# A change to a kernel

A Trainium2 kernel in raw Bass. Each change is traced through the code before it is run; then its result is given, and at the end why.

## The inputs

From the reference program:

~~~python
kernel_name = 'mk_dlrm_tower_d1_rec_r8_c8d416'
~~~

The reference program's inputs, by name, type and shape:

~~~text
dense_ctx: float32 [512, 16]
ids: int32 [512, 39]
tbl_0: float32 [1000, 16]
tbl_1: float32 [1250, 16]
tbl_2: float32 [125000, 16]
tbl_3: float32 [1250, 16]
tbl_4: float32 [1000, 16]
tbl_5: float32 [1250, 16]
tbl_6: float32 [1250, 16]
tbl_7: float32 [125000, 16]
tbl_8: float32 [1250, 16]
tbl_9: float32 [125000, 16]
tbl_10: float32 [125000, 16]
tbl_11: float32 [125000, 16]
tbl_12: float32 [12500, 16]
tbl_13: float32 [1000, 16]
tbl_14: float32 [125000, 16]
tbl_15: float32 [125000, 16]
tbl_16: float32 [12500, 16]
tbl_17: float32 [1000, 16]
tbl_18: float32 [1250, 16]
tbl_19: float32 [125000, 16]
tbl_20: float32 [1250, 16]
tbl_21: float32 [125000, 16]
tbl_22: float32 [12500, 16]
tbl_23: float32 [1250, 16]
tbl_24: float32 [12500, 16]
tbl_25: float32 [125000, 16]
tbl_26: float32 [1000, 16]
tbl_27: float32 [1000, 16]
tbl_28: float32 [1250, 16]
tbl_29: float32 [1000, 16]
tbl_30: float32 [1250, 16]
tbl_31: float32 [12500, 16]
tbl_32: float32 [1000, 16]
tbl_33: float32 [1250, 16]
tbl_34: float32 [1000, 16]
tbl_35: float32 [125000, 16]
tbl_36: float32 [1000, 16]
tbl_37: float32 [1000, 16]
tbl_38: float32 [125000, 16]
W_top1: float32 [400, 512]
b_top1: float32 [512]
W_top2: float32 [512, 256]
b_top2: float32 [256]
W_top3: float32 [256, 1]
L0_rec_W0: float32 [128, 1521]
L0_rec_b0: float32 [128]
L0_rec_W1: float32 [128, 4992]
L0_rec_b1: float32 [128]
L0_rec_W2: float32 [128, 4992]
L0_rec_b2: float32 [128]
~~~

## The kernel

This version passes the check below. Parts that the changes do not touch are left out, as marked.

~~~python
import itertools
from contextlib import ExitStack
import concourse.bass as bass
from concourse import mybir
ALU = mybir.AluOpType
ACT = mybir.ActivationFunctionType
AX_X = mybir.AxisListType.X
AX_XY = mybir.AxisListType.XY
F32 = mybir.dt.float32
F32R = mybir.dt.float32r
I32 = mybir.dt.int32
P = 128
B = 512
F = 39
D = 16
H = 128
TB = P // D
TILES = B // TB
QT = 4
QB = QT * TB
QN = QT * P
QUADS = TILES // QT
SHIFTS = (F + 1) // 2
SPC = 3
CHUNKS = -(-SHIFTS // SPC)
REP = SPC * F
XROWS = REP + CHUNKS - 1
FPG = P // QB
GATHERS = -(-F // FPG)
DG = 4
DI = D // DG
SIZES = [4, 4, 4, 4, 4, 4, 4, 4, 3, 4]
FIRST = [sum(SIZES[:g]) for g in range(len(SIZES))]
GROUPS = len(SIZES)
YBANKS = 5
KIND = "AADAADAADA"
DVE_GROUPS = [g for g in range(GROUPS) if KIND[g] == "D"]
ACT_GROUPS = [g for g in range(GROUPS) if KIND[g] == "A"]
DVE_STEPS = sum(SIZES[g] for g in DVE_GROUPS)
DVE_DONE = {g: sum(SIZES[x] for x in DVE_GROUPS if x <= g) for g in DVE_GROUPS}
ACT_STEPS = len(ACT_GROUPS)
SLOT = [4, 0, 6, 2, 8, 11, 13]
ADDED = [(0, 1), (2, 3)]
EARLY = slice(4, 10)
LATE = [slice(10, 16), slice(11, 17)]
ACCS = [10, 16]
BIASED = 15
PAIRS = 17
REDUCTIONS = 2
class Plan:
    def __init__(self, multiplied, ahead, summed, repeated, turned, kept, gathers, spread=1):
        self.multiplied, self.ahead, self.summed = multiplied, ahead, summed
        self.repeated, self.turned, self.kept, self.gathers = repeated, turned, kept, gathers
        self.spread = spread
STEADY = Plan(multiplied={(0, 0): [2], (0, 1): [3], (1, 0): [4], (1, 1): [5], (2, 0): [6]}, ahead={(3, 1): [0, 1]},
              summed={(0, 2): 0, (0, 5): 1, (0, 8): 2, (1, 1): 3, (1, 8): 4, (2, 8): 5, (3, 2): 6},
              repeated=(1, 1), turned=(2, 4), kept=(2, 6),
              gathers={(0, 1): 2, (1, 1): 2, (2, 1): 4, (3, 0): 1, (3, 1): 1})
PLANS = [
    Plan(multiplied={(1, 1): [0], (2, 0): [1], (2, 1): [2, 3, 4, 5], (3, 0): [6]}, ahead={},
         summed={(2, 1): 0, (2, 4): 1, (2, 7): 2, (3, 0): 3, (3, 2): 4, (3, 4): 5, (3, 6): 6},
         repeated=(3, 1), turned=(3, 8), kept=(3, 9), spread=2,
         gathers={(0, 1): 4, (1, 0): 1, (1, 1): 1, (3, 1): 4}),
    Plan(multiplied={(0, 0): [0], (0, 1): [1, 2], (1, 0): [3], (1, 1): [4], (2, 0): [5], (2, 1): [6]}, ahead={(3, 1): [0, 1]},
         summed={(0, 8): 0, (1, 1): 1, (1, 4): 2, (1, 7): 3, (2, 2): 4, (2, 7): 5, (3, 2): 6},
         repeated=(2, 1), turned=(2, 9), kept=(3, 0),
         gathers={(0, 1): 4, (1, 1): 3, (2, 1): 2, (3, 0): 1, (3, 1): 1}),
    Plan(multiplied={(0, 0): [2], (0, 1): [3], (1, 0): [4], (1, 1): [5], (2, 0): [6]}, ahead={(3, 1): [0, 1]},
         summed={(0, 2): 0, (0, 5): 1, (0, 8): 2, (1, 1): 3, (1, 8): 4, (2, 8): 5, (3, 2): 6},
         repeated=(2, 0), turned=(2, 6), kept=(2, 7),
         gathers={(0, 1): 3, (1, 1): 3, (2, 1): 4, (3, 0): 1, (3, 1): 2}),
] + [STEADY] * (QUADS - 3)
GATHERED_BEFORE = 6
FIRST_SUMMED_AFTER = {2: [0], 3: [1], 4: [2], 5: [3], 6: [4], 7: [5, 6]}
SECOND_TURNED_AFTER, SECOND_KEPT_AFTER = 3, 4
SUM_D_AFTER = 6
MLP_AFTER = {(0, 3): (0, 0), (1, 3): (1, 0), (2, 3): (0, 1), (3, 3): (1, 1)}
TURNS = ([("w2", g) for g in range(GROUPS)] + [("w1", g) for g in range(4)] + [("w0", 0), ("w0", 1)]
         + [("w1", g) for g in range(4, GROUPS)] + [("dense", 0)])
SPLIT_TURNS = [n for n, (what, g) in enumerate(TURNS) if what == "w1"]
W0_PARTS = 3
W2_PARTS = GROUPS // 2
SYM = F + CHUNKS - 1
def wait(engine, semaphore, value):
    if value > 0:
        engine.wait_ge(semaphore, value)
def gather_rows(g):
    return QB * min(FPG, F - FPG * g)
def laid_through(q):
    return 16 * FPG * DG * q
def chunk_rows(c):
    return F * sum(c + CHUNKS * a < SHIFTS for a in range(SPC))
def build(nc, dense_ctx, ids, bases, table, W_top1, b_top1, W_top2, b_top2, W_top3, W0, b0, W1, b1, W2, b2, out):
# ... lines 94 to 96 left out
    C = dense_ctx.shape[1]
    MC1, MC2 = M1 // P, M2 // P
    w2t_dram = nc.dram_tensor("w2t_dram", (P, F * H), F32, kind="Internal").ap()
    with ExitStack() as ctx:
        def sb(name, shape, dt=F32):
            return ctx.enter_context(nc.sbuf_tensor(name, shape, dt))
        def sem(name):
            return ctx.enter_context(nc.semaphore(name))
        ps_y = ctx.enter_context(nc.psum_tensor("ps_y", [P, YBANKS, 512], F32))
        ps_x1 = ctx.enter_context(nc.psum_tensor("ps_x1", [P, 512], F32))
        ps_tr = ctx.enter_context(nc.psum_tensor("ps_tr", [P, 512], F32))
        ps_g = ctx.enter_context(nc.psum_tensor("ps_g", [P, 512], F32))
# ... lines 109 to 123 left out
        index = sb("index", [P, 2, GATHERS], I32)
        rows = sb("rows", [P, 2, GATHERS, D])
        emb_room = sb("emb_room", [P, 2048])
        apart = emb_room[:, 0:XROWS * D].rearrange("p (f d) -> p f d", d=D)
        packed = emb_room[:, 0:XROWS * DI].rearrange("p (f d) -> p f d", d=DI)
        ident = sb("ident", [P, P])
        mask = sb("mask", [P, TB])
# ... lines 131 to 134 left out
        prod = sb("prod", [P, PAIRS, H, 2])
# ... lines 136 to 151 left out
        flat_g = g_all[:].rearrange("p j b -> p (j b)")
        w1_in = flat_g[:, 0:F * H]
        w2_in = flat_g[:, F * H:2 * F * H]
# ... lines 155 to 158 left out
        sym_at = dense_at + B // P * C
        sym = flat_g[:, sym_at:sym_at + SYM * F]
        pick = flat_g[:, sym_at + SYM * F:sym_at + SYM * F + REP]
        fold = flat_g[:, sym_at + SYM * F + REP:sym_at + SYM * F + REP + QB]
        h1 = g_all
        h2 = g_all[:, MC1:MC1 + MC2, :]
        gathered = [sem("gathered_0"), sem("gathered_1")]
# ... lines 166 to 168 left out
        w2_ld = [sem(f"w2_ld_{n}") for n in range(W2_PARTS)]
        dense_ld = sem("dense_ld")
        ident_zero, ident_made = sem("ident_zero"), sem("ident_made")
        mask_made = sem("mask_made")
        sym_made, sym_padded, w0_summed = sem("sym_made"), sem("sym_padded"), sem("w0_summed")
        pick_made, fold_made = sem("pick_made"), sem("fold_made")
        apart_zero, apart_dve, apart_act = sem("apart_zero"), sem("apart_dve"), sem("apart_act")
        first_x0, first_xa_moved, first_xa = sem("first_x0"), sem("first_xa_moved"), sem("first_xa")
        first_moved, first_z = sem("first_moved"), sem("first_z")
        first_summed, first_x1_hi, first_x1_lo = sem("first_summed"), sem("first_x1_hi"), sem("first_x1_lo")
# ... lines 179 to 183 left out
        laid_out = sem("laid_out")
        emb_made = sem("emb_made")
        emb_turned, x0_made = sem("emb_turned"), sem("x0_made")
# ... lines 187 to 192 left out
        xt_turned, xt_made, bd_made = sem("xt_turned"), sem("xt_made"), sem("bd_made")
        y_made = sem("y_made")
        dve_step, act_step, pool_step = sem("dve_step"), sem("act_step"), sem("pool_step")
# ... lines 196 to 204 left out
        def share_rest(queue, a):
            at = -CHUNKS * a % F
            queue.dma_start(xa[F * a:F * (a + 1), P:], x0[at:at + F, 0, P:]).then_inc(first_shared, 16)
        def cut_rest(queue, c):
            n = chunk_rows(c)
            queue.dma_start(bz[0:n, c, P:], x0[c:c + n, 0, P:]).then_inc(first_window[c], 16)
        def set_apart(copy, f):
            n = len(range(f, F, FPG))
            src = rows[QB * f:QB * (f + 1), 0, 0:n, :]
            dst = apart[QB * f:QB * (f + 1), 0:REP, :].rearrange("p (a f) d -> p a f d", f=F)[:, :, f:F:FPG, :]
            return copy(dst, src[:, None, :, :].broadcast_to([QB, SPC, n, D]))
        @block.sync
        def _(sp):
            def lay_out(q):
                wait(sp, gathered[q % 2], 16 * GATHERS * (q // 2 + 1))
                wait(sp, emb_turned, q)
                for f in range(FPG):
                    n = len(range(f, F, FPG))
                    src = rows[QB * f:QB * (f + 1), q % 2, 0:n, :]
                    for e in range(DG):
                        sp.dma_start(packed[QB * e:QB * (e + 1), f:F:FPG, :],
                                     src[:, :, DI * e:DI * (e + 1)]).then_inc(laid_out, 16)
            def share_rows(q, landed):
                wait(sp, z_made, CHUNKS * q)
                for a in range(SPC):
                    at = -CHUNKS * a % F
                    sp.dma_start(xa[F * a:F * (a + 1), :], x0[at:at + F, q % 2, :]).then_inc(landed, 16)
            def cut_window(q, c, landed):
                wait(sp, z_used, CHUNKS * (q - 1) + c + 1)
                n = chunk_rows(c)
                sp.dma_start(bz[0:n, c, :], x0[c:c + n, q % 2, :]).then_inc(landed, 16)
            sp.dma_start(ids_all[:], ids).then_inc(ids_ld, 16)
            for n in range(W2_PARTS):
                cols = slice(FIRST[2 * n] * H, (FIRST[2 * n + 1] + SIZES[2 * n + 1]) * H)
                sp.dma_start(w2_in[:, cols], W2[:, cols]).then_inc(w2_ld[n], 16)
            sp.dma_start(dense_in, dense_ctx.rearrange("(c p) d -> p c d", p=P)).then_inc(dense_ld, 16)
            for dst, src in ((b0_col[:], b0), (b2_col[:], b2)):
                sp.dma_start(dst, src.rearrange("(c p) -> p c", p=P),
                             allow_slow_non_contiguous=True).then_inc(small_ld, 16)
            sp.dma_start(b1_row[:], b1.rearrange("(a h) -> a h", a=1).broadcast_to([P, H])).then_inc(small_ld, 16)
            for g in range(GROUPS):
                cols = slice(FIRST[g] * H, (FIRST[g] + SIZES[g]) * H)
                sp.dma_start(w1_in[:, cols], W1[:, cols]).then_inc(w1_ld[g], 16)
            sp.wait_ge(x0_made, 1)
            for a in range(SPC):
                share_rest(sp, a)
            for c in range(1, CHUNKS, 2):
                cut_rest(sp, c)
            lay_out(1)
            sp.wait_ge(prep_act, len(TURNS))
            sp.dma_start(w2t_dram, w2_out).then_inc(w2_saved, 16)
            for q in range(1, QUADS):
# ... lines 257 to 280 left out
        @block.gpsimd
        def _(pool):
            def make_index(q):
                wait(pool, laid_out, laid_through(q - 2) if q > 1 else 0)
                if q == 2:
                    pool.wait_ge(apart_dve, 1)
                    pool.wait_ge(apart_act, 1)
                nc.gpsimd.tensor_tensor(index[:, q % 2, :], ids_all[:, q * GATHERS:(q + 1) * GATHERS], base[:],
                                        ALU.add).then_inc(index_made, 1)
                wait(pool, index_made, q + 1)
            def gather(q, g):
                n = gather_rows(g)
                pool.indirect_dma_start(
                    out=rows[0:n, q % 2, g, :], out_offset=None, in_=table,
                    in_offset=bass.IndirectOffsetOnAxis(ap=index[0:n, q % 2, g:g + 1], axis=0),
                ).then_inc(gathered[q % 2], 16)
            def repeat_rows(q):
                wait(pool, laid_out, laid_through(q))
                n, last = F * DI, (XROWS - REP) * DI
                nc.gpsimd.tensor_copy(emb_room[:, n:SPC * n].rearrange("p (r n) -> p r n", n=n),
                                      emb_room[:, None, 0:n].broadcast_to([P, SPC - 1, n]))
                nc.gpsimd.tensor_copy(emb_room[:, SPC * n:SPC * n + last], emb_room[:, 0:last]).then_inc(emb_made, 1)
            def multiply(q, c):
                if c == 0:
                    wait(pool, shared[q % 2], 16 * SPC * ((q + 1) // 2))
                    wait(pool, z_used, CHUNKS * (q - 1) + 1)
                if c == 1:
                    wait(pool, cut[q % 2], 16 * (CHUNKS - 1) * ((q + 1) // 2))
                r = chunk_rows(c)
                window = bz[0:r, c, :] if c else x0[0:r, q % 2, :]
                nc.gpsimd.tensor_tensor(bz[0:r, c, :], window, xa[0:r, :], ALU.mult).then_inc(z_made, 1)
            def add_groups(T, n):
                a, b = ADDED[n]
                wait(pool, act_step, ACT_STEPS * T + b + 1)
                nc.gpsimd.tensor_tensor(prod[:, SLOT[a]:SLOT[a] + 2], prod[:, SLOT[a]:SLOT[a] + 2],
                                        prod[:, SLOT[b]:SLOT[b] + 2], ALU.add).then_inc(pool_step, 1)
            nc.gpsimd.memset(ident[:], 0.0).then_inc(ident_zero, 1)
            pool.wait_ge(ident_zero, 1)
            nc.gpsimd.affine_select(out=ident[:], in_=ident[:], compare_op=ALU.not_equal, fill=1.0, base=0,
                                    pattern=[[-1, P]], channel_multiplier=1).then_inc(ident_made, 1)
            pool.wait_ge(ids_ld, 32)
            for q in range(2):
                make_index(q)
                for g in range(GATHERS):
                    gather(q, g)
            further = iter([(q, g) for q in range(2, QUADS) for g in range(GATHERS)])
            def between(q, ti, part):
                plan = PLANS[q]
                if q + 1 < QUADS:
                    for c in plan.multiplied.get((ti, part), ()):
                        multiply(q + 1, c)
                if q + 2 < QUADS:
                    if (ti, part) == plan.repeated:
                        repeat_rows(q + 2)
                    for c in plan.ahead.get((ti, part), ()):
                        multiply(q + 2, c)
                for n, g in itertools.islice(further, plan.gathers.get((ti, part), 0)):
                    if g == 0:
                        make_index(n)
                    gather(n, g)
                if (q, ti, part) == (0, 0, 1):
                    repeat_rows(1)
            make_index(2)
            for n, g in itertools.islice(further, GATHERED_BEFORE):
                gather(n, g)
            for T in range(TILES):
                for part in range(2):
                    add_groups(T, part)
                    between(T // QT, T % QT, part)
        @block.scalar
        def _(act):
# ... lines 352 to 356 left out
            def keep_x0(q):
                wait(act, z_made, CHUNKS * (q - 1))
                wait(act, emb_turned, q + 1)
                dst = x0[0:XROWS, q % 2, :].rearrange("p (t d b) -> p d t b", d=D, b=TB)
                src = ps_tr[0:XROWS].rearrange("p (d t b) -> p d t b", d=D, b=TB)
                nc.scalar.copy(dst, src).then_inc(x0_made, 1)
            def keep_xt(q):
                wait(act, dve_step, DVE_STEPS * QT * (q - 1))
                wait(act, xt_turned, q + 1)
                src = ps_tr[:, 0:QT * (F + 1)].rearrange("p (t j) -> p t j", t=QT)[:, :, 0:F]
                nc.scalar.copy(xt[:, q % 2], src).then_inc(xt_made, 1)
            def keep_x1(q):
                wait(act, y_made, GROUPS * QT * (q - 1))
                wait(act, z_used, CHUNKS * (q + 1))
                nc.scalar.activation(x1_hi[:, q % 2, :], ps_x1[:], ACT.Identity,
                                     bias=b0_col[:, 0:1]).then_inc(x1_hi_made, 1)
            def keep_turn(n):
                act.wait_ge(prep_tr, n + 1)
                bank = ps_y[:, n % YBANKS, :]
                what, g = TURNS[n]
                if what in ("w1", "w2"):
                    cols = slice(FIRST[g] * H, (FIRST[g] + SIZES[g]) * H)
                    dst, src = (w1_hi if what == "w1" else w2_out)[:, cols], bank[:, 0:SIZES[g] * H]
                elif what == "w0":
                    c = 4 * g
                    full = [x for x in range(c, min(c + 4, CHUNKS)) if chunk_rows(x) == REP]
                    if c + 4 >= CHUNKS:
                        r = chunk_rows(CHUNKS - 1)
                        nc.scalar.copy(w0t[0:r, CHUNKS - 1, :], bank[0:r, len(full) * H:(len(full) + 1) * H])
                    dst = w0t[0:REP, c:c + len(full), :]
                    src = bank[0:REP, 0:len(full) * H].rearrange("p (c h) -> p c h", h=H)
                else:
                    dst, src = dense_t[:], bank[0:C, :]
                nc.scalar.copy(dst, src).then_inc(prep_act, 1)
            for n in range(len(TURNS)):
                keep_turn(n)
            act.wait_ge(gathered[0], 16 * GATHERS)
            act.wait_ge(apart_zero, 1)
            for f in range(FPG // 2, FPG):
                ins = set_apart(nc.scalar.copy, f)
            ins.then_inc(apart_act, 1)
            act.wait_ge(emb_turned, 1)
            first = x0[0:XROWS, 0, 0:P].rearrange("p (d b) -> p d b", b=TB)
            rest = x0[0:XROWS, 0, P:].rearrange("p (t d b) -> p d t b", d=D, b=TB)
            turned = ps_tr[0:XROWS].rearrange("p (d t b) -> p d t b", d=D, b=TB)
            nc.scalar.copy(first, turned[:, :, 0, :]).then_inc(first_x0, 1)
            act.wait_ge(first_xa_moved, 1)
            nc.scalar.copy(xa[0:REP, 0:P], ps_g[0:REP, 0:P]).then_inc(first_xa, 1)
# ... lines 405 to 415 left out
            def keep_rest_x1():
                act.wait_ge(z_used, CHUNKS)
                nc.scalar.activation(x1_hi[:, 0, P:], ps_x1[:, P:], ACT.Identity,
                                     bias=b0_col[:, 0:1]).then_inc(x1_hi_made, 1)
            def scale(T, g):
                k = ACT_GROUPS.index(g)
                q, ti = T // QT, T % QT
                wait(act, reduced, REDUCTIONS * (T - 1) + (1 if k < 5 else 2))
                wait(act, y_made, GROUPS * T + g + 1)
                for m in range(SIZES[g]):
                    ins = nc.scalar.activation(prod[:, SLOT[k] + m // 2, :, m % 2], ps_y[:, g % YBANKS, m * H:(m + 1) * H],
                                               ACT.Copy, scale=xt[:, q % 2, ti, FIRST[g] + m:FIRST[g] + m + 1])
                ins.then_inc(act_step, 1)
            def keep_g(T):
                if T == 0:
                    act.wait_ge(w2_saved, 16)
                wait(act, g_summed, T + 1)
                src = ps_g[:, 0:(F + 1) * TB].rearrange("p (j b) -> p j b", b=TB)
                nc.scalar.copy(g_all[:, :, T * TB:(T + 1) * TB], src).then_inc(g_kept, 1)
            for T in range(TILES):
                q, ti = T // QT, T % QT
                if ti == 0:
                    act.wait_ge(xt_made, q + 1)
                for g in ACT_GROUPS:
                    scale(T, g)
                    if g == 6 and ti == PLANS[q].spread and q + 1 < QUADS:
                        keep_xt(q + 1)
                    if g == (4 if q > 0 else 6) and ti == 3 and q + 1 < QUADS:
                        keep_x1(q + 1)
                    if (T, g) == (0, 7):
                        keep_rest_x1()
                    if (T, g) == (1, SECOND_KEPT_AFTER):
                        keep_x0(1)
                    if q + 2 < QUADS and (ti, g) == PLANS[q].kept:
                        keep_x0(q + 2)
                    if g == 7 and T > 0:
                        keep_g(T - 1)
            keep_g(TILES - 1)
            act.wait_ge(bsum_made, 1)
            act.wait_ge(r3_summed, 1)
            nc.scalar.activation(r3, ps_r3, ACT.Identity, bias=b02_sum[:, 1:2]).then_inc(r3_made, 1)
# ... lines 457 to 465 left out
        def _(dve):
# ... lines 467 to 473 left out
            for a in range(SPC):
                at = -CHUNKS * a % F
                ins = nc.vector.tensor_copy(pick[:, F * a:F * (a + 1)], ident[:, at:at + F])
            ins.then_inc(pick_made, 1)
            nc.vector.tensor_reduce(fold[:], ident[:].rearrange("p (m c) -> p c m", c=QB), AX_X,
                                    ALU.add).then_inc(fold_made, 1)
            nc.vector.memset(emb_room[:, 0:XROWS * D], 0.0).then_inc(apart_zero, 1)
            dve.wait_ge(w0_ld, 16 * W0_PARTS)
            nc.vector.tensor_tensor(sym[:, 0:F * F].rearrange("p (u v) -> p u v", v=F),
                                    w0_in[:].rearrange("p (u v) -> p u v", v=F),
                                    w0_in[:].rearrange("p (v u) -> p u v", u=F), ALU.add).then_inc(sym_made, 1)
            dve.wait_ge(sym_made, 1)
            nc.vector.tensor_copy(sym[:, F * F:SYM * F], sym[:, 0:(SYM - F) * F]).then_inc(sym_padded, 1)
            dve.wait_ge(sym_padded, 1)
            def pair_sums(c, a, j, n):
                u = (j - CHUNKS * a) % F
                chunks = sum(x + CHUNKS * a < SHIFTS for x in range(CHUNKS)) - c
                dst = w0_sym[:, 0:CHUNKS * REP].rearrange("p (c r) -> p c r", r=REP)[:, c:c + chunks, F * a + j:F * a + j + n]
                at = F * (j + c) + u
                return nc.vector.tensor_copy(dst, sym_rows(at, chunks, n))
            def sym_rows(at, chunks, n):
                src = sym[:, at:at + 1]
                return bass.AP(src.tensor, src.offset, [list(src.ap[0]), [F, chunks], [F + 1, n]])
# ... lines 497 to 502 left out
            def spread(q):
                wait(dve, g_summed, QT * (q - 1))
                wait(dve, xt_made, q + 1)
                src = ps_tr[:, 0:QT * (F + 1)].rearrange("p (t j) -> p t j", t=QT)[:, :, 0:F]
                nc.vector.tensor_tensor(bd[:, q % 2, :, 0:F, :],
                                        src[:, :, :, None].broadcast_to([P, QT, F, TB]),
                                        mask[:, None, None, :].broadcast_to([P, QT, F, TB]),
                                        ALU.mult).then_inc(bd_made, 1)
            def split_x1(q):
                dve.wait_ge(x1_hi_made, q + 1)
                nc.vector.scalar_tensor_tensor(out=x1_lo[:, q % 2, :], in0=ps_x1[:], scalar=b0_col[:, 0:1],
                                               in1=x1_hi[:, q % 2, :], op0=ALU.add,
                                               op1=ALU.subtract).then_inc(x1_lo_made, 1)
            def sum_x1(q):
                nc.vector.tensor_reduce(r1[:, QB * q:QB * (q + 1)].rearrange("p (t b) -> p t b", b=TB),
                                        ps_x1[:].rearrange("p (t d b) -> p t b d", d=D, b=TB), AX_X,
                                        ALU.add).then_inc(r1_made, 1)
            for n in SPLIT_TURNS:
# ... lines 521 to 523 left out
                nc.vector.tensor_tensor(w1_lo[:, cols], ps_y[:, n % YBANKS, 0:SIZES[g] * H], w1_hi[:, cols],
                                        ALU.subtract).then_inc(prep_dve, 1)
            dve.wait_ge(gathered[0], 16 * GATHERS)
            dve.wait_ge(apart_zero, 1)
            for f in range(FPG // 2):
                set_apart(nc.vector.tensor_copy, f)
            for f in range(FPG):
                n = len(range(f, XROWS - REP, FPG))
                ins = nc.vector.tensor_copy(apart[QB * f:QB * (f + 1), REP + f:XROWS:FPG, :],
                                            rows[QB * f:QB * (f + 1), 0, 0:n, :])
            ins.then_inc(apart_dve, 1)
            dve.wait_ge(first_x0, 1)
            dve.wait_ge(first_xa, 1)
            nc.vector.tensor_tensor(bz[0:REP, 0, 0:P], x0[0:REP, 0, 0:P], xa[0:REP, 0:P], ALU.mult).then_inc(first_z, 1)
            for n in range(CHUNKS // 2):
                dve.wait_ge(first_moved, n + 1)
# ... lines 540 to 553 left out
            def split_rest_x1():
                dve.wait_ge(x1_hi_made, 1)
                nc.vector.scalar_tensor_tensor(out=x1_lo[:, 0, P:], in0=ps_x1[:, P:], scalar=b0_col[:, 0:1],
                                               in1=x1_hi[:, 0, P:], op0=ALU.add,
                                               op1=ALU.subtract).then_inc(x1_lo_made, 1)
            for c in range(3):
                multiply_rest(c)
            def scale_and_sum(T, g):
                q, ti = T // QT, T % QT
                dve.wait_ge(y_made, GROUPS * T + g + 1)
                for m in range(SIZES[g]):
                    done = DVE_DONE[g] - SIZES[g] + m
                    a = prod[:, ACCS[T % 2], :, done % 2]
                    y = ps_y[:, g % YBANKS, m * H:(m + 1) * H]
                    x = xt[:, q % 2, ti, FIRST[g] + m:FIRST[g] + m + 1]
                    wait(dve, dve_step, DVE_STEPS * T + done - 1)
                    if done < 2:
                        ins = nc.vector.tensor_scalar(a, y, x, None, ALU.mult)
                    else:
                        ins = nc.vector.scalar_tensor_tensor(out=a, in0=y, scalar=x, in1=a, op0=ALU.mult, op1=ALU.add)
                    ins.then_inc(dve_step, 1)
            def reduce_early(T):
                dve.wait_ge(act_step, ACT_STEPS * T + 5)
                dve.wait_ge(pool_step, len(ADDED) * (T + 1))
                wait(dve, reduced, REDUCTIONS * T)
                nc.vector.tensor_reduce(prod[:, BIASED, :, 0], prod[:, EARLY].rearrange("p n h l -> p h n l"), AX_XY,
                                        ALU.add).then_inc(reduced, 1)
            def reduce_late(T):
                dve.wait_ge(act_step, ACT_STEPS * (T + 1))
                dve.wait_ge(dve_step, DVE_STEPS * (T + 1))
                dve.wait_ge(reduced, REDUCTIONS * T + 1)
                wait(dve, g_summed, T - 1)
                nc.vector.tensor_reduce(x2[:, T % 2, :], prod[:, LATE[T % 2]].rearrange("p n h l -> p h n l"), AX_XY,
                                        ALU.add).then_inc(reduced, 1)
# ... lines 588 to 590 left out
            for T in range(TILES):
# ... lines 592 to 610 left out
                    split_rest_x1()
                    sum_x1(0)
                scale_and_sum(T, DVE_GROUPS[2])
                if ti == PLANS[q].spread and q + 1 < QUADS:
                    spread(q + 1)
                if T == TILES - QT:
                    dve.wait_ge(bsum_made, 1)
                    dve.wait_ge(r1_made, QUADS)
                    nc.vector.tensor_scalar(r1[:], r1[:], b02_sum[:, 0:1], None, ALU.add).then_inc(r1_done, 1)
            reduce_late(TILES - 1)
        @block.tensor
        def _(pe):
            def turn_first_rows():
                pe.wait_ge(apart_act, 1)
                pe.wait_ge(apart_dve, 1)
                pe.wait_ge(fold_made, 1)
                for d in range(D):
                    ins = nc.tensor.matmul(ps_tr[0:XROWS, d * QB:(d + 1) * QB], apart[:, :, d], fold[:],
                                           start=True, stop=True)
                ins.then_inc(emb_turned, 1)
            def turn_rows(q):
                pe.wait_ge(emb_made, q)
                pe.wait_ge(bd_made, q)
                for d in range(DI):
                    ins = nc.tensor.transpose(ps_tr[0:XROWS, d * P:(d + 1) * P], packed[:, :, d], ident[:])
                ins.then_inc(emb_turned, 1)
            def turn_x(q):
                pe.wait_ge(x0_made, q + 1)
                for t in range(QT):
                    ins = nc.tensor.transpose(ps_tr[:, t * (F + 1):t * (F + 1) + F],
                                              x0[0:F, q % 2, t * P:(t + 1) * P], ident[0:F, 0:F])
                ins.then_inc(xt_turned, 1)
            def layer0(q, c):
                r = chunk_rows(c)
                if c == 0:
                    wait(pe, x1_lo_made, q)
                    wait(pe, r1_made, q)
                pe.wait_ge(z_made, CHUNKS * q + c + 1)
                nc.tensor.matmul(ps_x1[:], w0t[0:r, c, :], bz[0:r, c, :], start=c == 0,
                                 stop=c == CHUNKS - 1).then_inc(z_used, 1)
            def turn_prep(n):
                if n >= YBANKS:
                    pe.wait_ge(prep_act, n - YBANKS + 1)
                    if n - YBANKS in SPLIT_TURNS:
                        pe.wait_ge(prep_dve, SPLIT_TURNS.index(n - YBANKS) + 1)
                bank = ps_y[:, n % YBANKS, :]
                what, g = TURNS[n]
                if what in ("w1", "w2"):
                    pe.wait_ge(w1_ld[g] if what == "w1" else w2_ld[g // 2], 16)
                if what in ("w1", "w2"):
                    src = w1_in if what == "w1" else w2_in
                    for m in range(SIZES[g]):
                        j = FIRST[g] + m
                        ins = nc.tensor.transpose(bank[:, m * H:(m + 1) * H], src[:, j * H:(j + 1) * H], ident[:])
                elif what == "w0":
                    pe.wait_ge(w0_summed, 1)
                    for c in range(4 * g, min(4 * g + 4, CHUNKS)):
                        r = chunk_rows(c)
                        ins = nc.tensor.transpose(bank[0:r, (c - 4 * g) * H:(c - 4 * g + 1) * H],
                                                  w0_sym[:, c * REP:c * REP + r], ident[:])
                else:
                    pe.wait_ge(dense_ld, 16)
                    for c in range(B // P):
                        ins = nc.tensor.transpose(bank[0:C, c * P:(c + 1) * P], dense_in[:, c, :], ident[:])
                ins.then_inc(prep_tr, 1)
            pe.wait_ge(ident_made, 1)
            for n in range(len(TURNS)):
                turn_prep(n)
            turn_first_rows()
            pe.wait_ge(prep_act, len(TURNS))
            pe.wait_ge(prep_dve, len(SPLIT_TURNS))
            pe.wait_ge(pick_made, 1)
            pe.wait_ge(first_x0, 1)
            first = x0[0:XROWS, 0, 0:P]
# ... lines 685 to 700 left out
            def sum_rest(c):
                pe.wait_ge(z_made, c + 1)
                r = chunk_rows(c)
                nc.tensor.matmul(ps_x1[:, P:], w0t[0:r, c, :], bz[0:r, c, P:], start=c == 0,
                                 stop=c == CHUNKS - 1).then_inc(z_used, 1)
            def layer1(T, g):
                h, ti = T // QT % 2, T % QT
                n = slice(ti * P, (ti + 1) * P)
                before, t = (g - YBANKS, T) if g >= YBANKS else (g + YBANKS, T - 1)
                if KIND[before] == "D":
                    wait(pe, dve_step, DVE_STEPS * t + DVE_DONE[before])
                else:
                    wait(pe, act_step, ACT_STEPS * t + ACT_GROUPS.index(before) + 1)
                cols = slice(FIRST[g] * H, (FIRST[g] + SIZES[g]) * H)
                y = ps_y[:, g % YBANKS, 0:SIZES[g] * H]
                hi, lo = x1_hi[:, h, n], x1_lo[:, h, n]
                nc.tensor.matmul(y, hi, w1_hi[:, cols], start=True, stop=False)
                nc.tensor.matmul(y, hi, w1_lo[:, cols], start=False, stop=False)
                nc.tensor.matmul(y, lo, w1_hi[:, cols], start=False, stop=True).then_inc(y_made, 1)
            def known_mlp1(m, part):
                if (m, part) == (0, 0):
                    pe.wait_ge(late_mlp, 16 * 6)
                    pe.wait_ge(bd_made, QUADS)
                    pe.wait_ge(x1_lo_made, QUADS)
                    pe.wait_ge(r1_made, QUADS)
                if (m, part) == (0, 1):
                    pe.wait_ge(r1_done, 1)
                w, z = (wt1[0:C, 3, m * P:(m + 1) * P], dense_t[:]) if part == 0 else (wt1[:, 0, m * P:(m + 1) * P], r1[:])
                nc.tensor.matmul(ps_h1[m], w, z, start=part == 0, stop=False)
            def sum_d(T):
                pe.wait_ge(reduced, REDUCTIONS * (T + 1))
                pe.wait_ge(bd_made, T // QT + 1)
                wait(pe, g_kept, T)
                nc.tensor.matmul(ps_g[:, 0:(F + 1) * TB], x2[:, T % 2, :],
                                 bd[:, T // QT % 2, T % QT].rearrange("p j b -> p (j b)"),
                                 start=True, stop=True).then_inc(g_summed, 1)
            for T in range(TILES):
# ... lines 738 to 742 left out
                    pe.wait_ge(x1_lo_made, q + 1)
                for g in range(GROUPS):
                    layer1(T, g)
                    if nxt and (ti, g) == (PLANS[q].spread, 4):
                        turn_x(q + 1)
                    if g == SUM_D_AFTER and T > 0:
                        sum_d(T - 1)
                    if T == 0:
                        for c in FIRST_SUMMED_AFTER.get(g, ()):
                            sum_rest(c)
                    if (T, g) == (1, SECOND_TURNED_AFTER):
                        turn_rows(1)
                    if q + 2 < QUADS and (ti, g) == PLANS[q].turned:
                        turn_rows(q + 2)
                    if nxt and (ti, g) in PLANS[q].summed:
                        layer0(q + 1, PLANS[q].summed[ti, g])
                    if not nxt and (ti, g) in MLP_AFTER:
                        known_mlp1(*MLP_AFTER[ti, g])
            for m in range(2, MC1):
# ... lines 762 to 793 left out
_TABLES = [f"tbl_{f}" for f in range(F)]
_REST = ["W_top1", "b_top1", "W_top2", "b_top2", "W_top3", "L0_rec_W0", "L0_rec_b0", "L0_rec_W1", "L0_rec_b1",
         "L0_rec_W2", "L0_rec_b2"]
def kernel(**inputs):
# ... lines 798 to 810 left out
    laid_out = {"ids": ids, "bases": bases.reshape(P, GATHERS), "table": table, "dense_ctx": inputs["dense_ctx"]}
    laid_out.update({name: inputs[name] for name in _REST})
    arrays, aps = {}, {}
    for name, a in laid_out.items():
        a = _np.ascontiguousarray(a)
        arrays[f"in_{name}"] = a
        aps[name] = nc.dram_tensor(f"in_{name}", a.shape, _mybir.dt.from_np(a.dtype), kind="ExternalInput").ap()
    out = nc.dram_tensor("out_y", (B, 1), F32, kind="ExternalOutput").ap()
# ... lines 819 to 822 left out
~~~

## The check

Each version is built for the chip and then run in the instruction-level simulator with its race detector on. The run must end, and the outputs must be finite and agree with the reference within bounds. A version can fail by a data race, a semaphore race, a deadlock, NaN or inf, wrong values, a read of memory that it has not written, or a refusal by the build. The simulator fills memory that was never written with NaN and refuses most reads of bytes that still belong to an earlier tile. The race detector takes semaphore waits and drains, with what follows from them, as order. Queue order serves between TensorE's matmuls and transposes, except in the row-tile case below; on another engine it does not order a compute instruction's write after an earlier compute instruction's read, whatever the distance. It also counts as data races, when nothing orders them, two engines on one PSUM bank and 32-partition quadrant, reads included; two matmuls from different row tiles of one tiling mode into one bank and quadrant; and two Pool instructions in which different Q7 cores both read or both write the same 16 partitions, the cores being counted from each operand's start partition. A wait on an engine's compute instruction covers its earlier compute instructions. Most reads of SBUF or PSUM bytes last written under another tensor's name are refused, padding included.

## Change 1, to the kernel above

~~~diff
--- before.py
+++ after.py
@@ -42,37 +42,23 @@
 SLOT = [4, 0, 6, 2, 8, 11, 13]
 ADDED = [(0, 1), (2, 3)]
 EARLY = slice(4, 10)
+EARLY_FIRST = slice(0, 10)
 LATE = [slice(10, 16), slice(11, 17)]
 ACCS = [10, 16]
 BIASED = 15
 PAIRS = 17
 REDUCTIONS = 2
-class Plan:
-    def __init__(self, multiplied, ahead, summed, repeated, turned, kept, gathers, spread=1):
-        self.multiplied, self.ahead, self.summed = multiplied, ahead, summed
-        self.repeated, self.turned, self.kept, self.gathers = repeated, turned, kept, gathers
-        self.spread = spread
-STEADY = Plan(multiplied={(0, 0): [2], (0, 1): [3], (1, 0): [4], (1, 1): [5], (2, 0): [6]}, ahead={(3, 1): [0, 1]},
-              summed={(0, 2): 0, (0, 5): 1, (0, 8): 2, (1, 1): 3, (1, 8): 4, (2, 8): 5, (3, 2): 6},
-              repeated=(1, 1), turned=(2, 4), kept=(2, 6),
-              gathers={(0, 1): 2, (1, 1): 2, (2, 1): 4, (3, 0): 1, (3, 1): 1})
-PLANS = [
-    Plan(multiplied={(1, 1): [0], (2, 0): [1], (2, 1): [2, 3, 4, 5], (3, 0): [6]}, ahead={},
-         summed={(2, 1): 0, (2, 4): 1, (2, 7): 2, (3, 0): 3, (3, 2): 4, (3, 4): 5, (3, 6): 6},
-         repeated=(3, 1), turned=(3, 8), kept=(3, 9), spread=2,
-         gathers={(0, 1): 4, (1, 0): 1, (1, 1): 1, (3, 1): 4}),
-    Plan(multiplied={(0, 0): [0], (0, 1): [1, 2], (1, 0): [3], (1, 1): [4], (2, 0): [5], (2, 1): [6]}, ahead={(3, 1): [0, 1]},
-         summed={(0, 8): 0, (1, 1): 1, (1, 4): 2, (1, 7): 3, (2, 2): 4, (2, 7): 5, (3, 2): 6},
-         repeated=(2, 1), turned=(2, 9), kept=(3, 0),
-         gathers={(0, 1): 4, (1, 1): 3, (2, 1): 2, (3, 0): 1, (3, 1): 1}),
-    Plan(multiplied={(0, 0): [2], (0, 1): [3], (1, 0): [4], (1, 1): [5], (2, 0): [6]}, ahead={(3, 1): [0, 1]},
-         summed={(0, 2): 0, (0, 5): 1, (0, 8): 2, (1, 1): 3, (1, 8): 4, (2, 8): 5, (3, 2): 6},
-         repeated=(2, 0), turned=(2, 6), kept=(2, 7),
-         gathers={(0, 1): 3, (1, 1): 3, (2, 1): 4, (3, 0): 1, (3, 1): 2}),
-] + [STEADY] * (QUADS - 3)
-GATHERED_BEFORE = 6
+MULTIPLIED_IN = {(0, 0): [2], (0, 1): [3], (1, 0): [4], (1, 1): [5], (2, 0): [6]}
+MULTIPLIED_AHEAD = {(3, 1): [0, 1]}
+GATHERED_IN = {(0, 1): range(0, 2), (1, 1): range(2, 4), (2, 1): range(4, 8), (3, 0): range(8, 9),
+               (3, 1): range(9, GATHERS)}
+REPEATED_IN = (1, 1)
+TURNED_AFTER, KEPT_AFTER = (2, 4), (2, 6)
+THIRD_TURNED_AFTER, THIRD_KEPT_AFTER = (2, 9), (3, 0)
+SUMMED_AFTER = {(0, 2): 0, (0, 5): 1, (0, 8): 2, (1, 1): 3, (1, 8): 4, (2, 8): 5, (3, 2): 6}
+SECOND_SUMMED_AFTER = {(1, 9): 0, (2, 1): 1, (2, 3): 2, (2, 5): 3, (2, 7): 4, (3, 0): 5, (3, 2): 6}
 FIRST_SUMMED_AFTER = {2: [0], 3: [1], 4: [2], 5: [3], 6: [4], 7: [5, 6]}
-SECOND_TURNED_AFTER, SECOND_KEPT_AFTER = 3, 4
+SECOND_REGROUPED_AFTER, SECOND_TURNED_AFTER, SECOND_KEPT_AFTER = 3, 7, 7
 SUM_D_AFTER = 6
 MLP_AFTER = {(0, 3): (0, 0), (1, 3): (1, 0), (2, 3): (0, 1), (3, 3): (1, 1)}
 TURNS = ([("w2", g) for g in range(GROUPS)] + [("w1", g) for g in range(4)] + [("w0", 0), ("w0", 1)]
@@ -87,7 +73,7 @@
 def gather_rows(g):
     return QB * min(FPG, F - FPG * g)
 def laid_through(q):
-    return 16 * FPG * DG * q
+    return 16 * FPG * DG * (q - 1)
 def chunk_rows(c):
     return F * sum(c + CHUNKS * a < SHIFTS for a in range(SPC))
 def build(nc, dense_ctx, ids, bases, table, W_top1, b_top1, W_top2, b_top2, W_top3, W0, b0, W1, b1, W2, b2, out):
@@ -124,7 +110,6 @@
         index = sb("index", [P, 2, GATHERS], I32)
         rows = sb("rows", [P, 2, GATHERS, D])
         emb_room = sb("emb_room", [P, 2048])
-        apart = emb_room[:, 0:XROWS * D].rearrange("p (f d) -> p f d", d=D)
         packed = emb_room[:, 0:XROWS * DI].rearrange("p (f d) -> p f d", d=DI)
         ident = sb("ident", [P, P])
         mask = sb("mask", [P, TB])
@@ -159,7 +144,6 @@
         sym_at = dense_at + B // P * C
         sym = flat_g[:, sym_at:sym_at + SYM * F]
         pick = flat_g[:, sym_at + SYM * F:sym_at + SYM * F + REP]
-        fold = flat_g[:, sym_at + SYM * F + REP:sym_at + SYM * F + REP + QB]
         h1 = g_all
         h2 = g_all[:, MC1:MC1 + MC2, :]
         gathered = [sem("gathered_0"), sem("gathered_1")]
@@ -171,8 +155,8 @@
         ident_zero, ident_made = sem("ident_zero"), sem("ident_made")
         mask_made = sem("mask_made")
         sym_made, sym_padded, w0_summed = sem("sym_made"), sem("sym_padded"), sem("w0_summed")
-        pick_made, fold_made = sem("pick_made"), sem("fold_made")
-        apart_zero, apart_dve, apart_act = sem("apart_zero"), sem("apart_dve"), sem("apart_act")
+        pick_made = sem("pick_made")
+        regrouped_dve, regrouped_act, regrouped_pool = sem("regrouped_dve"), sem("regrouped_act"), sem("regrouped_pool")
         first_x0, first_xa_moved, first_xa = sem("first_x0"), sem("first_xa_moved"), sem("first_xa")
         first_moved, first_z = sem("first_moved"), sem("first_z")
         first_summed, first_x1_hi, first_x1_lo = sem("first_summed"), sem("first_x1_hi"), sem("first_x1_lo")
@@ -208,11 +192,12 @@
         def cut_rest(queue, c):
             n = chunk_rows(c)
             queue.dma_start(bz[0:n, c, P:], x0[c:c + n, 0, P:]).then_inc(first_window[c], 16)
-        def set_apart(copy, f):
+        def regroup(copy, q, f):
             n = len(range(f, F, FPG))
-            src = rows[QB * f:QB * (f + 1), 0, 0:n, :]
-            dst = apart[QB * f:QB * (f + 1), 0:REP, :].rearrange("p (a f) d -> p a f d", f=F)[:, :, f:F:FPG, :]
-            return copy(dst, src[:, None, :, :].broadcast_to([QB, SPC, n, D]))
+            for e in range(DG):
+                ins = copy(packed[QB * e:QB * (e + 1), f:F:FPG, :],
+                           rows[QB * f:QB * (f + 1), q, 0:n, DI * e:DI * (e + 1)])
+            return ins
         @block.sync
         def _(sp):
             def lay_out(q):
@@ -234,14 +219,14 @@
                 n = chunk_rows(c)
                 sp.dma_start(bz[0:n, c, :], x0[c:c + n, q % 2, :]).then_inc(landed, 16)
             sp.dma_start(ids_all[:], ids).then_inc(ids_ld, 16)
-            for n in range(W2_PARTS):
-                cols = slice(FIRST[2 * n] * H, (FIRST[2 * n + 1] + SIZES[2 * n + 1]) * H)
-                sp.dma_start(w2_in[:, cols], W2[:, cols]).then_inc(w2_ld[n], 16)
             sp.dma_start(dense_in, dense_ctx.rearrange("(c p) d -> p c d", p=P)).then_inc(dense_ld, 16)
             for dst, src in ((b0_col[:], b0), (b2_col[:], b2)):
                 sp.dma_start(dst, src.rearrange("(c p) -> p c", p=P),
                              allow_slow_non_contiguous=True).then_inc(small_ld, 16)
             sp.dma_start(b1_row[:], b1.rearrange("(a h) -> a h", a=1).broadcast_to([P, H])).then_inc(small_ld, 16)
+            for n in range(W2_PARTS):
+                cols = slice(FIRST[2 * n] * H, (FIRST[2 * n + 1] + SIZES[2 * n + 1]) * H)
+                sp.dma_start(w2_in[:, cols], W2[:, cols]).then_inc(w2_ld[n], 16)
             for g in range(GROUPS):
                 cols = slice(FIRST[g] * H, (FIRST[g] + SIZES[g]) * H)
                 sp.dma_start(w1_in[:, cols], W1[:, cols]).then_inc(w1_ld[g], 16)
@@ -250,7 +235,6 @@
                 share_rest(sp, a)
             for c in range(1, CHUNKS, 2):
                 cut_rest(sp, c)
-            lay_out(1)
             sp.wait_ge(prep_act, len(TURNS))
             sp.dma_start(w2t_dram, w2_out).then_inc(w2_saved, 16)
             for q in range(1, QUADS):
@@ -281,10 +265,13 @@
         @block.gpsimd
         def _(pool):
             def make_index(q):
-                wait(pool, laid_out, laid_through(q - 2) if q > 1 else 0)
+                wait(pool, laid_out, laid_through(q - 2) if q > 3 else 0)
                 if q == 2:
-                    pool.wait_ge(apart_dve, 1)
-                    pool.wait_ge(apart_act, 1)
+                    pool.wait_ge(regrouped_dve, 1)
+                    pool.wait_ge(regrouped_act, 1)
+                if q == 3:
+                    pool.wait_ge(regrouped_pool, 1)
+                    pool.wait_ge(regrouped_act, 2)
                 nc.gpsimd.tensor_tensor(index[:, q % 2, :], ids_all[:, q * GATHERS:(q + 1) * GATHERS], base[:],
                                         ALU.add).then_inc(index_made, 1)
                 wait(pool, index_made, q + 1)
@@ -295,7 +282,11 @@
                     in_offset=bass.IndirectOffsetOnAxis(ap=index[0:n, q % 2, g:g + 1], axis=0),
                 ).then_inc(gathered[q % 2], 16)
             def repeat_rows(q):
-                wait(pool, laid_out, laid_through(q))
+                if q == 1:
+                    pool.wait_ge(regrouped_pool, 1)
+                    pool.wait_ge(regrouped_act, 2)
+                else:
+                    pool.wait_ge(laid_out, laid_through(q))
                 n, last = F * DI, (XROWS - REP) * DI
                 nc.gpsimd.tensor_copy(emb_room[:, n:SPC * n].rearrange("p (r n) -> p r n", n=n),
                                       emb_room[:, None, 0:n].broadcast_to([P, SPC - 1, n]))
@@ -323,27 +314,41 @@
                 make_index(q)
                 for g in range(GATHERS):
                     gather(q, g)
-            further = iter([(q, g) for q in range(2, QUADS) for g in range(GATHERS)])
+            make_index(2)
+            gather(2, 0)
+            pool.wait_ge(gathered[1], 16 * GATHERS)
+            pool.wait_ge(emb_turned, 1)
+            for f in range(FPG // 2, FPG):
+                ins = regroup(nc.gpsimd.tensor_copy, 1, f)
+            ins.then_inc(regrouped_pool, 1)
+            repeat_rows(1)
+            for g in range(1, GATHERS):
+                gather(2, g)
+            for c in range(CHUNKS):
+                multiply(1, c)
+            make_index(3)
+            for g in range(4):
+                gather(3, g)
+            repeat_rows(2)
+            for g in range(4, GATHERS):
+                gather(3, g)
+            for c in MULTIPLIED_AHEAD[3, 1]:
+                multiply(2, c)
             def between(q, ti, part):
-                plan = PLANS[q]
                 if q + 1 < QUADS:
-                    for c in plan.multiplied.get((ti, part), ()):
+                    for c in MULTIPLIED_IN.get((ti, part), ()):
                         multiply(q + 1, c)
                 if q + 2 < QUADS:
-                    if (ti, part) == plan.repeated:
+                    if (ti, part) == REPEATED_IN:
                         repeat_rows(q + 2)
-                    for c in plan.ahead.get((ti, part), ()):
+                    for c in MULTIPLIED_AHEAD.get((ti, part), ()):
                         multiply(q + 2, c)
-                for n, g in itertools.islice(further, plan.gathers.get((ti, part), 0)):
-                    if g == 0:
-                        make_index(n)
-                    gather(n, g)
-                if (q, ti, part) == (0, 0, 1):
-                    repeat_rows(1)
-            make_index(2)
-            for n, g in itertools.islice(further, GATHERED_BEFORE):
-                gather(n, g)
-            for T in range(TILES):
+                if q + 3 < QUADS:
+                    if (ti, part) == (0, 0):
+                        make_index(q + 3)
+                    for g in GATHERED_IN.get((ti, part), ()):
+                        gather(q + 3, g)
+            for T in range(QT, TILES):
                 for part in range(2):
                     add_groups(T, part)
                     between(T // QT, T % QT, part)
@@ -391,10 +396,9 @@
             for n in range(len(TURNS)):
                 keep_turn(n)
             act.wait_ge(gathered[0], 16 * GATHERS)
-            act.wait_ge(apart_zero, 1)
             for f in range(FPG // 2, FPG):
-                ins = set_apart(nc.scalar.copy, f)
-            ins.then_inc(apart_act, 1)
+                ins = regroup(nc.scalar.copy, 0, f)
+            ins.then_inc(regrouped_act, 1)
             act.wait_ge(emb_turned, 1)
             first = x0[0:XROWS, 0, 0:P].rearrange("p (d b) -> p d b", b=TB)
             rest = x0[0:XROWS, 0, P:].rearrange("p (t d b) -> p d t b", d=D, b=TB)
@@ -438,15 +442,20 @@
                     act.wait_ge(xt_made, q + 1)
                 for g in ACT_GROUPS:
                     scale(T, g)
-                    if g == 6 and ti == PLANS[q].spread and q + 1 < QUADS:
+                    if g == 6 and ti == 1 and q + 1 < QUADS:
                         keep_xt(q + 1)
-                    if g == (4 if q > 0 else 6) and ti == 3 and q + 1 < QUADS:
+                    if g == 4 and ti == 3 and q + 1 < QUADS:
                         keep_x1(q + 1)
                     if (T, g) == (0, 7):
                         keep_rest_x1()
-                    if (T, g) == (1, SECOND_KEPT_AFTER):
+                    if (T, g) == (0, SECOND_REGROUPED_AFTER):
+                        act.wait_ge(gathered[1], 16 * GATHERS)
+                        for f in range(FPG // 2):
+                            ins = regroup(nc.scalar.copy, 1, f)
+                        ins.then_inc(regrouped_act, 1)
+                    if (T, g) == (0, SECOND_KEPT_AFTER):
                         keep_x0(1)
-                    if q + 2 < QUADS and (ti, g) == PLANS[q].kept:
+                    if q + 2 < QUADS and (ti, g) == (KEPT_AFTER if q > 0 else THIRD_KEPT_AFTER):
                         keep_x0(q + 2)
                     if g == 7 and T > 0:
                         keep_g(T - 1)
@@ -475,9 +484,6 @@
                 at = -CHUNKS * a % F
                 ins = nc.vector.tensor_copy(pick[:, F * a:F * (a + 1)], ident[:, at:at + F])
             ins.then_inc(pick_made, 1)
-            nc.vector.tensor_reduce(fold[:], ident[:].rearrange("p (m c) -> p c m", c=QB), AX_X,
-                                    ALU.add).then_inc(fold_made, 1)
-            nc.vector.memset(emb_room[:, 0:XROWS * D], 0.0).then_inc(apart_zero, 1)
             dve.wait_ge(w0_ld, 16 * W0_PARTS)
             nc.vector.tensor_tensor(sym[:, 0:F * F].rearrange("p (u v) -> p u v", v=F),
                                     w0_in[:].rearrange("p (u v) -> p u v", v=F),
@@ -524,14 +530,15 @@
                 nc.vector.tensor_tensor(w1_lo[:, cols], ps_y[:, n % YBANKS, 0:SIZES[g] * H], w1_hi[:, cols],
                                         ALU.subtract).then_inc(prep_dve, 1)
             dve.wait_ge(gathered[0], 16 * GATHERS)
-            dve.wait_ge(apart_zero, 1)
             for f in range(FPG // 2):
-                set_apart(nc.vector.tensor_copy, f)
-            for f in range(FPG):
-                n = len(range(f, XROWS - REP, FPG))
-                ins = nc.vector.tensor_copy(apart[QB * f:QB * (f + 1), REP + f:XROWS:FPG, :],
-                                            rows[QB * f:QB * (f + 1), 0, 0:n, :])
-            ins.then_inc(apart_dve, 1)
+                ins = regroup(nc.vector.tensor_copy, 0, f)
+            ins.then_inc(regrouped_dve, 1)
+            dve.wait_ge(regrouped_dve, 1)
+            dve.wait_ge(regrouped_act, 1)
+            n, last = F * DI, (XROWS - REP) * DI
+            nc.vector.tensor_copy(emb_room[:, n:SPC * n].rearrange("p (r n) -> p r n", n=n),
+                                  emb_room[:, None, 0:n].broadcast_to([P, SPC - 1, n]))
+            nc.vector.tensor_copy(emb_room[:, SPC * n:SPC * n + last], emb_room[:, 0:last]).then_inc(emb_made, 1)
             dve.wait_ge(first_x0, 1)
             dve.wait_ge(first_xa, 1)
             nc.vector.tensor_tensor(bz[0:REP, 0, 0:P], x0[0:REP, 0, 0:P], xa[0:REP, 0:P], ALU.mult).then_inc(first_z, 1)
@@ -574,9 +581,9 @@
                     ins.then_inc(dve_step, 1)
             def reduce_early(T):
                 dve.wait_ge(act_step, ACT_STEPS * T + 5)
-                dve.wait_ge(pool_step, len(ADDED) * (T + 1))
+                wait(dve, pool_step, len(ADDED) * (T + 1 - QT))
                 wait(dve, reduced, REDUCTIONS * T)
-                nc.vector.tensor_reduce(prod[:, BIASED, :, 0], prod[:, EARLY].rearrange("p n h l -> p h n l"), AX_XY,
+                nc.vector.tensor_reduce(prod[:, BIASED, :, 0], prod[:, EARLY if T >= QT else EARLY_FIRST].rearrange("p n h l -> p h n l"), AX_XY,
                                         ALU.add).then_inc(reduced, 1)
             def reduce_late(T):
                 dve.wait_ge(act_step, ACT_STEPS * (T + 1))
@@ -611,7 +618,7 @@
                     split_rest_x1()
                     sum_x1(0)
                 scale_and_sum(T, DVE_GROUPS[2])
-                if ti == PLANS[q].spread and q + 1 < QUADS:
+                if ti == 1 and q + 1 < QUADS:
                     spread(q + 1)
                 if T == TILES - QT:
                     dve.wait_ge(bsum_made, 1)
@@ -620,17 +627,9 @@
             reduce_late(TILES - 1)
         @block.tensor
         def _(pe):
-            def turn_first_rows():
-                pe.wait_ge(apart_act, 1)
-                pe.wait_ge(apart_dve, 1)
-                pe.wait_ge(fold_made, 1)
-                for d in range(D):
-                    ins = nc.tensor.matmul(ps_tr[0:XROWS, d * QB:(d + 1) * QB], apart[:, :, d], fold[:],
-                                           start=True, stop=True)
-                ins.then_inc(emb_turned, 1)
             def turn_rows(q):
-                pe.wait_ge(emb_made, q)
-                pe.wait_ge(bd_made, q)
+                pe.wait_ge(emb_made, q + 1)
+                wait(pe, bd_made, q)
                 for d in range(DI):
                     ins = nc.tensor.transpose(ps_tr[0:XROWS, d * P:(d + 1) * P], packed[:, :, d], ident[:])
                 ins.then_inc(emb_turned, 1)
@@ -676,7 +675,7 @@
             pe.wait_ge(ident_made, 1)
             for n in range(len(TURNS)):
                 turn_prep(n)
-            turn_first_rows()
+            turn_rows(0)
             pe.wait_ge(prep_act, len(TURNS))
             pe.wait_ge(prep_dve, len(SPLIT_TURNS))
             pe.wait_ge(pick_made, 1)
@@ -743,19 +742,20 @@
                     pe.wait_ge(x1_lo_made, q + 1)
                 for g in range(GROUPS):
                     layer1(T, g)
-                    if nxt and (ti, g) == (PLANS[q].spread, 4):
+                    if nxt and (ti, g) == (1, 4):
                         turn_x(q + 1)
                     if g == SUM_D_AFTER and T > 0:
                         sum_d(T - 1)
                     if T == 0:
                         for c in FIRST_SUMMED_AFTER.get(g, ()):
                             sum_rest(c)
-                    if (T, g) == (1, SECOND_TURNED_AFTER):
+                    if (T, g) == (0, SECOND_TURNED_AFTER):
                         turn_rows(1)
-                    if q + 2 < QUADS and (ti, g) == PLANS[q].turned:
+                    if q + 2 < QUADS and (ti, g) == (TURNED_AFTER if q > 0 else THIRD_TURNED_AFTER):
                         turn_rows(q + 2)
-                    if nxt and (ti, g) in PLANS[q].summed:
-                        layer0(q + 1, PLANS[q].summed[ti, g])
+                    order = SUMMED_AFTER if q > 0 else SECOND_SUMMED_AFTER
+                    if nxt and (ti, g) in order:
+                        layer0(q + 1, order[ti, g])
                     if not nxt and (ti, g) in MLP_AFTER:
                         known_mlp1(*MLP_AFTER[ti, g])
             for m in range(2, MC1):
~~~

### Trace

1. Hunks in order.
- Constants: `EARLY_FIRST = slice(0, 10)` added. `Plan`/`PLANS` become fixed tables, with separate entries for quad 0.
- `laid_through(q)` becomes 256·(q−1). `apart` and `fold` go; semaphores `regrouped_dve/act/pool` arrive. `set_apart` becomes `regroup`, writing `packed`.
- Sync: small loads move ahead of W2; `lay_out(1)` is removed.
- Pool: new waits in `make_index` and `repeat_rows`; a straight-line prelude (regroup of quad 1, all of `multiply(1, c)`, gathers of quads 2 and 3, `repeat_rows(2)`, `multiply(2, 0..1)`); the tile loop starts at T=4.
- Scalar: regroup of quad 0, regroup of quad 1 at (0,3), `keep_x0(1)` at (0,7), `keep_xt` at ti=1, `keep_x1` after g=4.
- Vector: memset and fold go; regroup and repeat of quad 0 arrive; `reduce_early` changes its slice and wait.
- Tensor: `turn_rows(0)` replaces the matmuls; `emb_made` target is q+1; issue points move.

2. Initialisation. Is every byte of `packed` written without the memset? Four f cover the 39 columns (n = 10, 10, 10, 9), and four e cover partitions 0–127. The source for f=3 stops at slot 8, so the unwritten slot 9 on partitions 96–127 (`gather_rows(9)` = 96) is never read. The regroup fills elements 0:156, the repeat 156:468 and 468:492, and 492 = `XROWS * DI`. Closed.

3. Values. `turn_rows(0)` puts d·128 + e·32 + b into `ps_tr`, so the unpacked depth index is 4d+e where the data is depth 4e+d. Is the old true order needed? It is one permutation for all 123 rows; `sum_x1` sums over d, and later quads already carry it. Products pair equal depths, so nothing changes.

4. Quad 0 ordering. Vector writes f=0,1 and Scalar f=2,3 of `packed`, interleaved but disjoint 16-byte runs. The repeat waits `regrouped_dve` 1 and `regrouped_act` 1. `emb_made` sits on the last copy, and a wait on it covers the earlier copy. `turn_rows(0)` waits `emb_made` 1; `wait(pe, bd_made, 0)` emits nothing, and `ps_tr` has no earlier user in the printed lines. Closed.

5. Quad 1 regroup. Scalar runs it after `scale(0, 3)`, having already waited `emb_turned` 1; Pool waits `emb_turned` 1 itself. So Tensor's read of quad 0's `packed`, and Vector's repeat before it, precede both. Both wait `gathered[1]` 160. `make_index(3)` waits `regrouped_pool` 1 and `regrouped_act` 2 before any gather(3), so neither `rows[1]` nor the count 160 is disturbed early. Likewise gather(2) follows `regrouped_dve` 1 and `regrouped_act` 1, guarding `rows[0]` and `gathered[0]`.

6. Pool cores. Do the shifted 32-partition copies clash? Source starts are 64 and 96, destinations 0, 32, 64, 96. Counted from each start, the first 16 partitions are core 0 and the next core 1, so every block of 16 keeps one core among all eight copies. A 128-partition instruction gives partitions 32–47 to core 2 instead. Before them, `make_index(2)` ends in `wait(pool, index_made, 3)`, which covers earlier Pool compute. After them, `repeat_rows(1)` first waits `regrouped_pool` 1. The Trainium skill says consecutive Pool instructions are no barrier between cores; these waits supply one. gather(2,0) in between is a DMA on `index` and `rows[0]`, not on the copied bytes. Closed on both sides.

7. `emb_made` now has two incrementers. Pool's first increment follows `emb_turned` 1, which follows Vector's increment. `turn_rows(1)` needs 2, `turn_rows(15)` needs 16: Vector 1, prelude 2, loop quads 3–15 make 16. No ambiguity.

8. `laid_out` counts. lay_out(2) supplies 256 = `laid_through(2)`; quad 3 reaches 512. `make_index(4)` waits 256 and `make_index(5)` 512. lay_out(3) waits `emb_turned` 3, after `repeat_rows(2)` saw 256, so targets stay distinct. Sync's loop body is left out; lay_out from quad 2 on is taken from there.

9. Deadlock at the start. Tensor after (0,7) issues `sum_rest(5)`, `sum_rest(6)`, then `turn_rows(1)`, needing `emb_made` 2 and `bd_made` 1. `emb_made` 2 needs Scalar's regroup after g=3, whose y is already made. Scalar at (0,7) does `keep_rest_x1` (`z_used` 7, issued before the turn), then `keep_x0(1)`. Is `bd_made` 1 possible before `layer1(0, 8)`? Where `spread(0)` is called is left out; the printed tail after Vector's group 8 holds only `spread(q + 1)` at ti=1, so it is not in that tail. No printed line makes a cycle.

10. Pool prelude against the others. `multiply(1, 0)` needs shared[1] = 48 and `z_used` 1; share_rows(1) needs `z_made` 7, which also orders Vector's `z_made` increments before Pool's. The cuts need `z_used` up to 7, all from T=0. Tensor's layer0(1,0..4) at (1,9)–(2,7) need `z_made` 8–12 from Pool, which at that point waits on nothing later than T=0. `repeat_rows(2)` needs lay_out(2): `gathered[0]` 320, already issued, and `emb_turned` 2. Then turn_rows(2) at (2,9) has `emb_made` 3, and `bd_made` 2 from T=1. `keep_x0(2)` at (3,0) follows. `multiply(2, 0..1)` needs quad 2's share and cuts, `z_used` to 14 at (3,2). Nothing through T=3 waits on Pool adds.

11. `ps_tr` at the new points. `turn_x(1)` waits `x0_made` 2, so Scalar has finished reading. `keep_xt(1)` and `spread(1)` both read the bank, separated by `xt_made` 2. turn_rows(2) waits `bd_made` 2, after both. For q=1, turn_x(2) waits `x0_made` 3 and turn_rows(3) waits `bd_made` 3. Closed.

12. Reductions, T<4. Scalar's k=0..4 fill slots 4–5, 0–1, 6–7, 2–3, 8–9, each group of size 4. `EARLY_FIRST` sums 0:10, equal to Pool's adds followed by 4:10. `act_step` 7T+5 covers all five. Scalar's next write into them waits `reduced` 2(T−1)+1, after that read. At T=4 `pool_step` 2 is awaited, and Pool has then added exactly two pairs; at T=63 it is 120 = 60·2. Closed.

13. `ps_x1`. layer0(1,0) at (1,9) waits `x1_lo_made` 1 and `r1_made` 1, so Vector is done with the bank. `keep_x1(1)` after g=4 of T=3 waits `z_used` 14, reached at (3,2), before `layer1(3, 4)`. layer0(2,0) at (4,2) waits `x1_lo_made` 2 and `r1_made` 2; those Vector calls are left out, though `split_x1` follows an `x1_hi_made` that only comes earlier now.

14. Coverage. `multiply(2, 2..6)` runs in q=1, and the last is `multiply(15, 6)` at q=14. Gathers 4–15 come from q=1..12. Index slots are reused only after `laid_through(q - 2)` or the regroup waits. The Vector and Scalar copies with shifted starts have one SBUF tensor input, and no printed Vector instruction has two SBUF tensor inputs that start in different quadrants, so the two-quadrant hang rule does not apply. No tensor grows.

15. No printed line shows a fault. The riskiest access is Pool's shifted regroup into `packed`, followed by a 128-partition repeat over the same partitions; `pool.wait_ge(regrouped_pool, 1)` closes it, with `emb_turned` 1 closing the reuse. Remaining doubt is in the Sync loop and the left-out Vector calls. The forecast is a pass.

Verdict before the run: it passes the check (chance of passing: 82 in 100).

### Result

The version failed with a data race.

~~~text
RaceCondition: Serialization hazard (Pool instruction with Q7 core 4 reading SBUF partitions 64-79 then Pool instruction with Q7 core 0 reading SBUF partitions 64-79): the earlier instruction completes at semaphore $100 >= 176 and engine Pool has only waited for $100 >= 160 when the current instruction issues; two Q7 cores both reading, or both writing, the same 16 SBUF partitions at the same time can corrupt data and hang the Pool engine (seen on trn2 hardware). Make the Pool engine wait for the earlier instruction's completion before it issues the current one.
Earlier instruction:
I-680 :  PL DMACopy out=[dt.float32@rows_set:[[320, 128], [1, 16]]] in=[dt.float32@in_table_set:[[16, 1587250], [1, 16]], dt.int32@index_set:[[20, 128], [1, 1]], R[Pool_last_index_678]] queue=qPoolDynamic mode=Copy oob_is_err=True cce_op=AluOpType.bypass single_packet=False ant_dge_precooked=False  update:S[gathered_0]+=16
Current instruction:
I-683 :  PL TensorCopy wait:S[emb_turned]>=1 out=[dt.float32@emb_room_set+8:[[2048, 32], [16, 10], [1, 4]]] in=[dt.float32@rows_set+20640:[[320, 32], [16, 10], [1, 4]]] 
~~~

## Trying a fix

The earlier instruction, `gather(2, 0)`, reads `index` on 128 partitions, so core 4 serves 64-79. The current one, the first `regroup` copy at f=2, e=0, reads `rows` from partition 64, so core 0 serves 64-79. The gather completes at `gathered_0` 176: ten gathers of quad 0 give 160, this one adds 16. Pool knows only 160, through `regrouped_dve` and `regrouped_act`. Waits on `gathered[1]` and `emb_turned` cover other instructions. The added prelude set this off; for this gather step 6 looked only for overlapping bytes, but the hazard goes by partitions. Pool must wait for 176 before the copies. Waiting there keeps the early gather in place. All eight copies sit behind it, and `repeat_rows(1)` already waits `regrouped_pool` 1 before further gathers. No other printed Pool operand starts off partition 0.

~~~diff
--- before.py
+++ after.py
@@ -317,4 +317,5 @@
             make_index(2)
             gather(2, 0)
+            pool.wait_ge(gathered[0], 16 * (GATHERS + 1))
             pool.wait_ge(gathered[1], 16 * GATHERS)
             pool.wait_ge(emb_turned, 1)
~~~

The wait counts all eleven gathers issued on `gathered[0]`, and the twelfth comes after it, so 176 is neither ambiguous nor unreachable. `gathered[1]` 160 covers quad 1's gathers, and `index_made` 3 covers the index adds. No deadlock follows, since `gather(2, 0)` needs nothing beyond waits that Pool has already passed. The remaining risk is a fault hidden behind this one, most likely in the left-out Sync loop or Vector calls. Chance of passing: 83 in 100.

The patched version passed the check.

The pass bears out the cause: with `gathered[0]` 176 awaited, the hazard is gone and no second fault showed; the patched version was not run on a chip. The patch cures the fault by ordering the gather before all eight copies. It gives up the overlap of `gather(2, 0)` with those copies. Issuing that gather after `repeat_rows(1)`, which waits `regrouped_pool` 1, is another place to mend.

## Why change 1 failed

The deciding rule comes from the check and the message: two Pool instructions in which different Q7 cores both read, or both write, the same 16 partitions need a wait between them, whatever tensors they touch. Here both read. In the first passing kernel the printed Pool operands start at partition 0, so each block kept one core. The hazard is real on trn2, so a chip could be harmed too; no chip run is shown.

The trace in hindsight. Step 6 went wrong. It counted the cores of the shifted copies correctly, then dismissed the neighbour: "gather(2,0) in between is a DMA on `index` and `rows[0]`, not on the copied bytes. Closed on both sides." It assumed that the hazard needs shared bytes. The check as printed speaks of "two Pool instructions" and "the same 16 partitions", not of the same tensor.

The wait on `index_made` that step 6 cites comes before the gather and cannot cover it. Step 15 repeats the error with "No printed line shows a fault." The wait that it names does close the repeat, but the open neighbour was the gather. The counts recomputed in steps 7, 8 and 12 stand.

To carry over. When a Pool compute instruction gets an operand that does not start at partition 0, compare its partitions and cores with every Pool instruction not yet waited for, reads with reads and writes with writes, indirect DMAs and their index reads included, even where no bytes are shared.
